# A change to a kernel

A Trainium2 kernel in raw Bass. Each change is traced through the code before it is run; then its result is given, and at the end why.

## The inputs

From the reference program:

~~~python
kernel_name = 'mk_flamingo_gated_d1_seqx_r2_3d3e7c'
~~~

The reference program's inputs, by name, type and shape:

~~~text
x: float32 [8, 224, 1024]
ctx_2048: float32 [8, 750, 1024]
g_xattn: float32 [1]
g_ffn: float32 [1]
L0_xattn_Wq: float32 [1024, 1024]
L0_xattn_Wk: float32 [1024, 1024]
L0_xattn_Wv: float32 [1024, 1024]
L0_ffn_w1: float32 [2816, 1024]
L0_ffn_w2: float32 [2816, 1024]
L0_ffn_w3: float32 [1024, 2816]
~~~

## The kernel

This version passes the check below. Parts that the changes do not touch are left out, as marked.

~~~python
from contextlib import ExitStack
import concourse.bass as bass
from concourse import mybir
ALU = mybir.AluOpType
ACT = mybir.ActivationFunctionType
AX_X = mybir.AxisListType.X
F32 = mybir.dt.float32
F32R = mybir.dt.float32r
F16 = mybir.dt.float16
BF16 = mybir.dt.bfloat16
P = 128
B, S, D = 8, 224, 1024
SK = 750
NH, DH = 32, 32
F = 2816
KC = D // P
TOK = B * S
NT = TOK // P
KT, KW = 6, 125
G, HG = 4, 8
GC = HG * DH
U = G * B
NQ = 4 * KT
VW = 2 * DH + 1
NC = B * KT
CB = 12
# ... lines 27 to 31 left out
HD2 = 2 * DH
RING = 7
LT = S // 2
QW = LT + P
# ... lines 36 to 41 stand in the diff
NSP = 2 * FJ
HB = FJ * 256
MP = 2 * P
NM = TOK // MP
# ... lines 46 to 53 left out
def wait(eng, sem, n):
    if not isinstance(n, int) or n > 0:
        eng.wait_ge(sem, n)
def flamingo_kernel(nc, x_d, ctx_d, wq_d, wkv_d, wffn_d, gates_d, out_d):
# ... lines 58 to 61 left out
    hid_d = nc.dram_tensor("hidden", [P, FJ, TOK], F32, kind="Internal").ap()
    top = ExitStack()
    def sem(name):
        return top.enter_context(nc.semaphore(name))
    def sb(scope, name, shape, dt):
        return scope.enter_context(nc.sbuf_tensor(name, shape, dt))
    with top:
# ... lines 69 to 76 left out
        tanhs = sb(top, "tanhs", [P, 2], F32)
        gsum = sb(top, "gsum", [P, 2 * WPAIRS], F32)
        gmat = sb(top, "gmat", [P, 3], F32)
        thr = sb(top, "thr", [P, 3, 3], F32)
        oraw = sb(top, "oraw", [P, 2, 2, HG, VW], F32)
# ... lines 82 to 97 left out
        unsc = sb(top, "unsc", [P, G, B], F32)
# ... lines 99 to 105 left out
        ps = top.enter_context(nc.psum_tensor("ps", [P, 8, 512], F32))
        def bank(b, dt=F32):
            v = ps[:, b, :]
            return v if dt == F32 else v.bitcast(dt)
# ... lines 110 to 115 stand in the diff
        wkp = [sb(ab, f"wk{g}", [P, 2, KC, 512], F16) for g in range(G - 1)]
        wqraw_scope = ExitStack()
        wqraw = sb(wqraw_scope, "wqraw", [P, KC, 512], F32)
        wqraw_scope.close()
        wkp.append(sb(ab, f"wk{G - 1}", [P, 2, KC, 512], F16))
        early = ExitStack()
        cstream = sb(early, "cstream", [P, 4, KC, KW], F32)
        cjunk = sb(early, "cjunk", [P, D], BF16)
        wjunk = sb(early, "wjunk", [P, 2, 512], BF16)
        xn = sb(early, "xn", [P, D], F32)
        sb(early, "early_unused", [P, ((RING - 1) * 2 * KC * P * 2 - 4 * KC * KW * 4 - D * 2 - 2 * 512 * 2 - D * 4) // 2], F16)
        qsq = sb(early, "qsq", [P, 16, DH], F32)
        qhat = sb(early, "qhat", [P, 16, DH], F32)
        early.close()
# ... lines 130 to 152 left out
        plo = sb(pb, "plo", [P, 6, 2, QW], F16)
        ksq = sb(pb, "ksq", [P, HG, DH], F32)
        khat = sb(pb, "khat", [P, HG, DH], F32)
        knat = sb(pb, "knat", [P, 2, HG, 4, DH], F16)
        gbuf = sb(pb, "gbuf", [P, D], F32)
        pb.close()
        ab.close()
        pc = ExitStack()
        xT = [sb(pc, "xT0", [P, 2, BLK, 4, CW], F16)]
        wraw = [None, sb(pc, "wraw1", [P, 2, D], F32)]
        sb(pc, "pc_unused", [P, HB + FJ * D + FJ * 2 * MP - 2 * BLK * 4 * CW - 4 * D], F16)
        wraw[0] = sb(pc, "wraw0", [P, 2, D], F32)
        wneg = sb(pc, "wneg", [P, D], BF16)
        w12q = sb(pc, "w12q", [P, 2, 2, KC, P], BF16)
# ... lines 167 to 184 stand in the diff
        wq_in = [sem(f"wq_in{i}") for i in range(KC)]
        wqhi_ready = sem("wqhi_ready"); wqlo_ready = sem("wqlo_ready")
        x_in = [sem(f"x_in{i}") for i in range(2)]
        mv_ready = sem("mv_ready"); vep_ready = sem("vep_ready")
# ... lines 189 to 213 left out
        pool_step = sem("pool_step"); att_ready = sem("att_ready")
# ... lines 215 to 222 left out
        xnTa_ready = sem("xnTa_ready"); xnTd_ready = sem("xnTd_ready")
        w_in = [sem(f"w_in{i}") for i in range(3)]
        wneg_ready = sem("wneg_ready"); wquant_ready = sem("wquant_ready")
# ... lines 226 to 232 stand in the diff
        sg_ready = [sem(f"sg_ready{i}") for i in range(2)]; hf_ready = [sem(f"hf_ready{i}") for i in range(2)]
        hid_saved = [sem(f"hid_saved{i}") for i in range(2)]
        hid_in = [sem(f"hid_in{i}") for i in range(2)]
        x1_in = [sem(f"x1_in{i}") for i in range(2)]
        y_ready = sem("y_ready"); ob_ready = sem("ob_ready")
        out_saved = [sem(f"out_saved{i}") for i in range(2)]
# ... lines 239 to 241 left out
        def units(eng, unit):
            for u in range(U):
                unit(u, u % 2, min(u, 2), u // G, u % G)
            unit(U, 0, U, None, None)
# ... lines 246 to 259 left out
        def block_pair(b, q):
            rows = ca[0:LT, (2 * b + q % 2) % 4, :]
            return rows[:, HD:D] if q == 3 else rows
        def pair_width(q):
            return HD if q == 3 else D
# ... lines 265 to 268 left out
        def splits(u, t):
            if u == 0 and t < KT - 1:
                return [t + 1]
            if u % G == G - 1 and u < U - 1:
# ... lines 273 to 279 stand in the diff
        P1, P5, P6, P3, P7, P2, P4 = range(1, 8)
        T1, T2, T3, T4 = range(1, 5)
# ... lines 282 to 287 stand in the diff
            return (k - U) * NQ + r if k >= U else -1
        def stream_tiles(i, c):
            n = 4 * (i - 1) + 2 * c
            return (n, n + 1) if 0 <= n < NC else ()
        def chunk_at(i):
            return CHUNK_STEPS.index(i) if i in CHUNK_STEPS else None
# ... lines 294 to 308 left out
        def phase_b_over(eng):
            eng.wait_ge(pv_done, NQ * U)
            eng.wait_ge(o_ready, 8 * U)
        block = top.enter_context(nc.Block())
        @block.sync
        def _(sp):
# ... lines 315 to 380 left out
            def turn_x(ld, parts=(0, 1)):
                b, q = ld // 4, ld % 4
                n = pair_width(q) // HD
                cols = slice(b % (B // 2) * LT, b % (B // 2) * LT + LT)
# ... lines 385 to 407 left out
            def unit_b(u, par, k, b, g):
# ... lines 409 to 464 left out
                if k == U:
                    turn_k(U - 1, 4)
                    turn_k(U - 1, 5)
                    sp.wait_ge(kv_ready, KT * U)
# ... lines 469 to 475 left out
                    cn_save(4 * B - 5)
            for u in range(U):
                unit_b(u, u % 2, min(u, 2), u // G, u % G)
            unit_b(U, 0, U, None, None)
# ... lines 480 to 483 left out
            def save_hid(n, half):
                c, j = n // FJ, n % FJ
                sp.wait_ge(hf_ready[half], n + 1)
# ... lines 487 to 494 stand in the diff
                             ).then_inc(w12_saved[j % 2], 16)
            def load_w12(j):
                sp.wait_ge(h_ready, product(FJ + j - 2, P4))
                sp.wait_ge(t_ready, combo(FJ + j - 2, T4))
                sp.dma_start(w12q[:, j % 2, :, :, :].rearrange("p m k n -> p m (k n)"), w12_d[j, :, :, :]
                             ).then_inc(w12_in[j % 2], 16)
            def load_w3(j):
                wait(sp, w3_ready, j - 1)
                sp.dma_start(wraw[0][:, j % 2, :], wffn_d[FJ + j // 2, :, j % 2, :]).then_inc(w3_in[j % 2], 16)
            save_w12(0)
            later = list(range(2 * B, 4 * B - 4))
# ... lines 506 to 525 left out
            for half in range(2):
                save_hid(FJ - 1, half)
            load_w12(1)
            for n in range(FJ, NSP):
                j = n - FJ
                if j:
                    for half in range(2):
                        save_hid(n - 1, half)
# ... lines 534 to 545 stand in the diff
            for i in range(2):
                sp.wait_ge(hid_saved[i], 16 * NSP)
            sp.wait_ge(w3_ready, FJ)
# ... lines 549 to 576 stand in the diff
        def _(pool):
            pool.memset(ident[:, :], 0.0).then_inc(pool_step, 1)
            pool.memset(identh[:, :], 0.0).then_inc(pool_step, 1)
            pool.memset(ones[:, :], 1.0).then_inc(consts_ready, 1)
# ... lines 581 to 589 left out
            def x_rstd(i, par):
                pool.wait_ge(mv_ready, i + 1)
                wait(pool, xrs_ready, i)
                pool.tensor_tensor(vep[:, :], bag[:, par, 1:2], lneps[:, :], ALU.add).then_inc(vep_ready, 1)
# ... lines 594 to 596 left out
            def q_rstd(h):
                pool.wait_ge(qss_ready, h + 1)
                wait(pool, qrs_ready, h)
                pool.tensor_tensor(qms[:, :], qss[:, :], rmseps[:, :], ALU.add).then_inc(qms_ready, 1)
# ... lines 601 to 635 left out
            def attend_out(a, par, qt):
                n = LT
                o = oraw[0:n, par, qt, :, :]
                done = a * 8 + 4 * qt
# ... lines 640 to 710 left out
        def _(act):
# ... lines 712 to 719 left out
            for n in range(2 * KC):
                kc, cols = n % KC, slice(512 * (n // KC), 512 * (n // KC) + 512)
# ... lines 722 to 745 left out
            def half(h, c):
# ... lines 747 to 756 left out
            def step_a(i, par, last):
                first = isinstance(i, int) and i == 0
# ... lines 759 to 787 left out
            def unit_b(u, par, k, b, g):
                for r in range(NQ):
# ... lines 790 to 815 left out
                    if j == 3 and behind(k, t, 1):
# ... lines 817 to 820 left out
                        act.activation(knat[0:KW, pt, :, 0::2, :], khat[0:KW, :, :].unsqueeze(2).to_broadcast([KW, HG, 2, DH]),
                                       ACT.Copy).then_inc(khi_ready, 1)
# ... lines 823 to 827 left out
                    if (r - OLAG) % 6 == 0 and attends(k, r, OLAG):
# ... lines 829 to 831 left out
                        if w == 0:
                            wait(act, att_ready, (u - 2) * 2)
                            if k == 1:
                                act.wait_ge(wssq_ready, WQ * G)
                        for qt in range(2):
                            c0 = 2 * VW * qt
                            act.activation(oraw[0:LT, op, qt, 2 * pr:2 * pr + 2, :],
                                           bank(6 + pr % 2)[0:LT, c0:c0 + 2 * VW].rearrange(
                                               "p (h d) -> p h d", d=VW), ACT.Copy).then_inc(o_ready, 1)
# ... lines 841 to 864 left out
            def gate(n, half):
                wait(act, hf_ready[half], n)
                if half == 0:
                    act.wait_ge(c11_ready, n + 1)
                else:
# ... lines 870 to 892 stand in the diff
                    gate(n - 1, 0)
                for i in range(1, 4):
                    keep(n, i)
# ... lines 896 to 907 stand in the diff
                dve.wait_ge(x_in[par], (i - par) * 8 + 16)
                wait(dve, mv_ready, i)
                wait(dve, xn_ready, i - 1)
# ... lines 911 to 914 left out
            def x_norm2(i, par):
                dve.wait_ge(xrs_ready, i + 1)
                wait(dve, xT_ready, i)
                dve.tensor_scalar(xn[:, :], xraw[:, par, :], bag[:, par, 0:1], xrs[:, par, :], ALU.subtract,
                                  ALU.mult).then_inc(xn_ready, 1)
            def x_low(i, par):
                dve.wait_ge(xhi_ready, i + 1)
                dve.tensor_tensor(xlo[:, par, :], ps[:, 0:2, :].rearrange("p b n -> p (b n)"),
                                  xhi[:, par, :].bitcast(F32), ALU.subtract).then_inc(xlo_ready, 1)
# ... lines 924 to 927 left out
            for n in range(2 * KC):
                kc, cols = n % KC, slice(512 * (n // KC), 512 * (n // KC) + 512)
# ... lines 930 to 932 left out
                dve.tensor_tensor(wqlo[:, kc, cols], wqraw[:, kc, :], wqhi[:, kc, cols].bitcast(F32),
                                  ALU.subtract).then_inc(wqlo_ready, 1)
# ... lines 935 to 940 left out
            def w_norm(g, sums):
                dve.wait_ge(wsum_ready, g + 1)
                dve.tensor_reduce(wsum[:, g:g + 1], sums, AX_X, ALU.add).then_inc(wfr_step, 1)
# ... lines 944 to 946 left out
            def w_tables(g):
                dve.wait_ge(wsc_ready, g + 1)
                dve.scalar_tensor_tensor(out=winv[:, g:g + 1], in0=wfr[:, g:g + 1], scalar=1.0 / V_UNIT,
                                         in1=wsc[:, g:g + 1], op0=ALU.mult, op1=ALU.mult).then_inc(wtab_step, 1)
# ... lines 951 to 955 left out
            def ctx_norms(n):
                dve.wait_ge(csum_ready, n + 1)
                dve.tensor_scalar(cfr[:, CB * n:CB * n + CB], bank(5)[:, 256 + CB * n:256 + CB * n + CB], SQ_MIN, SQ_UNIT,
                                  ALU.max, ALU.mult).then_inc(cfr_ready, 1)
            def ctx_tables(n):
                cols, bs = slice(CB * n, CB * n + CB), slice(2 * n, 2 * n + 2)
# ... lines 962 to 964 left out
                dve.tensor_tensor(cinv[:, cols], cfr[:, cols], csc[:, cols], ALU.mult).then_inc(ctab_step, 1)
# ... lines 966 to 995 left out
            def step_a(i, par, last):
                first = isinstance(i, int) and i == 0
# ... lines 998 to 1036 left out
            def ln_stats(i):
                x1 = ca[0:LT, i % 4, :]
                dve.wait_ge(att_ready, (G * (i // 2) + G - 1) * 2 + i % 2 + 1)
# ... lines 1040 to 1050 left out
            def negative(src, m):
                wait(dve, wquant_ready, quantised["w12"])
                wait(dve, w3_ready, quantised["w3"])
                dve.tensor_scalar(wneg[:, :], src, thr[:, 2, m:m + 1], None, ALU.is_lt).then_inc(wneg_ready, 1)
            def ternary(dst, src, m, done):
                dve.wait_ge(wneg_ready, sum(quantised.values()) + 1)
                dve.scalar_tensor_tensor(out=dst, in0=src, scalar=thr[:, 1, m:m + 1], in1=wneg[:, :],
                                         op0=ALU.is_gt, op1=ALU.subtract).then_inc(done, 1)
            quantised = {"w12": 0, "w3": 0}
            def quantise_low(j, m):
                if m == 0:
                    dve.wait_ge(w_in[j % 3], 32 * (j // 3 + 1))
                negative(wraw[j % 3][:, m, :], m)
            def quantise_high(j, m):
                s = j % 2
                if m == 0:
                    wait(dve, w12_saved[s], 16 * (j // 2))
                    if j >= 2:
                        dve.wait_ge(h_ready, product(j - 2, P4))
                        dve.wait_ge(t_ready, combo(j - 2, T4))
                ternary(w12q[:, s, m, :, :].rearrange("p k n -> p (k n)"), wraw[j % 3][:, m, :], m, wquant_ready)
                quantised["w12"] += 1
            def quantise(j, m):
                quantise_low(j, m)
# ... lines 1075 to 1085 stand in the diff
                    dve.wait_ge(wquant_ready, 2 * n + 2)
                else:
                    dve.wait_ge(w12_in[n % 2], 16 * ((n - FJ) // 2 + 1))
                if n >= 2:
                    dve.wait_ge(h_ready, product(n - 2, P4))
                dve.tensor_tensor(t[:, 0, :, :], w[:, 1, 0:4, :], w[:, 0, 0:4, :], ALU.subtract).then_inc(t_ready, 1)
            def combo_b(n):
                w, t = w12q[:, n % 2, :, :, :], wT[:, n % 2, :, :, :]
                dve.wait_ge(t_ready, combo(n, T1))
                dve.tensor_tensor(t[:, 2, :, :], w[:, 1, 4:8, :], t[:, 0, :, :], ALU.subtract).then_inc(t_ready, 1)
            def combo_c(n):
                w, t = w12q[:, n % 2, :, :, :], wT[:, n % 2, :, :, :]
                dve.tensor_tensor(t[:, 1, :, :], w[:, 1, 4:8, :], w[:, 1, 0:4, :], ALU.subtract).then_inc(t_ready, 1)
            def combo_d(n):
                w, t = w12q[:, n % 2, :, :, :], wT[:, n % 2, :, :, :]
                dve.wait_ge(t_ready, combo(n, T2))
                dve.tensor_tensor(t[:, 3, :, :], w[:, 0, 4:8, :], t[:, 2, :, :], ALU.subtract).then_inc(t_ready, 1)
# ... lines 1103 to 1111 left out
            def thresholds():
# ... lines 1113 to 1116 left out
                dve.tensor_scalar(thr[:, 1, :], thr[:, 0, :], 0.5, None, ALU.mult).then_inc(thr_step, 1)
                dve.tensor_scalar(thr[:, 2, :], thr[:, 0, :], -0.5, None, ALU.mult).then_inc(thr_step, 1)
                dve.wait_ge(thr_step, 3)
            def unit_b(u, par, k, b, g):
                for r in range(NQ):
# ... lines 1122 to 1132 left out
                    if j == 0 and behind(k, t, 2):
                        dve.wait_ge(khi_ready, Tb)
                        dve.tensor_tensor(knat[0:KW, 1 - pt, :, 1::2, :],
                                          khat[0:KW, :, :].unsqueeze(2).to_broadcast([KW, HG, 2, DH]),
                                          knat[0:KW, 1 - pt, :, 0::2, :], ALU.subtract).then_inc(klo_ready, 1)
                    if j == 0 and behind(k, t, 1):
                        dve.wait_ge(ksq_ready, Tb + 1)
                        wait(dve, krs_ready, Tb)
                        dve.tensor_reduce(kss[0:KW, :], ksq[0:KW, :, :], AX_X, ALU.add).then_inc(kss_ready, 1)
# ... lines 1142 to 1153 left out
                    if j == 2 and behind(k, t, 1):
                        dve.wait_ge(krs_ready, Tb + 1)
                        wait(dve, klo_ready, Tb)
                        dve.scalar_tensor_tensor(
                            out=khat[0:KW, :, :], in0=bank(pt)[0:KW, 0:GC].rearrange("p (h d) -> p h d", d=DH),
                            scalar=ROOT, in1=krs[0:KW, :].unsqueeze(2).to_broadcast([KW, HG, DH]),
                            op0=ALU.mult, op1=ALU.mult).then_inc(khat_ready, 1)
# ... lines 1161 to 1171 left out
                    if attends(k, r, SHIFT + 1):
                        e = r - SHIFT - 1
                        dve.wait_ge(phi_ready, (u - 1) * NQ + e + 1)
                        dve.tensor_tensor(plo[0:KW, e % 6, :, 0:S],
                                          pf[0:KW, e % 6, :].rearrange("p (t n) -> p t n", t=2),
                                          phi[0:KW, e % 6, :, 0:S], ALU.subtract).then_inc(plo_ready, 1)
# ... lines 1178 to 1183 left out
                    if k == U and r == 20:
                        combo_b(0)
                    if k == U and r == 21:
                        combo_c(0)
                    if k == U and r == 22:
# ... lines 1189 to 1192 left out
                    if j == 0:
                        for bb, n in ln_at(u, t, LN_NORM):
                            ln_norm(2 * bb + n)
# ... lines 1196 to 1206 stand in the diff
                dve.tensor_tensor(hf[:, n % 2, half, :], hf[:, n % 2, half, :], sg[:, half, :], ALU.mult
                                  ).then_inc(hf_ready[half], 1)
            def sums(n):
                b0 = 4 * (n % 2)
                dve.wait_ge(h_ready, product(n, P3))
# ... lines 1212 to 1214 left out
                dve.tensor_tensor(hf[:, n % 2, 0, :], bank(b0 + 1)[:, 0:CW], kept[:, n % 2, 2, :], ALU.add
                                  ).then_inc(c12_ready, 1)
                dve.wait_ge(kept_ready, 4 * n + 4)
                dve.tensor_tensor(hf[:, n % 2, 1, :], kept[:, n % 2, 3, :], kept[:, n % 2, 1, :], ALU.add
                                  ).then_inc(c22_ready, 1)
                dve.wait_ge(h_ready, product(n, P2))
# ... lines 1221 to 1226 stand in the diff
                if n:
                    for half in range(2):
                        gated(n - 1, half)
# ... lines 1230 to 1233 left out
                if n + 1 < NSP:
                    combos(n + 1)
                sums(n)
                if n in LATE_STATS:
# ... lines 1238 to 1264 stand in the diff
            def x_transpose(i):
                pe.wait_ge(xn_ready, i + 1)
                wait(pe, xlo_ready, i)
                for kc in range(KC):
                    mm = pe.transpose(ps[:, kc // 4, (kc % 4) * P:(kc % 4) * P + P],
                                      xn[:, kc * P:kc * P + P], ident[:, :])
                mm.then_inc(xT_ready, 1)
            def q_half(h, i, par, c, first):
                pe.wait_ge(xlo_ready, i + 1)
                wait(pe, qhat_ready, h - 3)
                for kc in range(KC):
                    if first:
                        pe.wait_ge(wqlo_ready, KC * c + kc + 1)
                    cols = slice(512 * c, 512 * c + 512)
                    for n, (a, w) in enumerate(((xhi, wqhi), (xhi, wqlo), (xlo, wqhi))):
                        mm = pe.matmul(bank(q_bank(h)), a[:, par, kc * P:kc * P + P], w[:, kc, cols],
                                       start=(kc == 0 and n == 0), stop=(kc == KC - 1 and n == 2))
                mm.then_inc(q_ready, 1)
# ... lines 1283 to 1290 left out
            def step_a(i, par, last):
                first = isinstance(i, int) and i == 0
                for c in range(2):
                    q_half(2 * i + c, i, par, c, first)
                    if c == 0:
                        wait(pe, cfr_ready, sum(n < i for n in CHUNK_STEPS))
                        wait(pe, wfr_step, 2 * sum(n < i for n in W_A_SUMS))
# ... lines 1298 to 1304 left out
            def block_product(n, bk, blk, weights, first):
                x = xT[n // FJ]
                for kc in range(4):
                    for part in range(2):
                        mm = pe.matmul(bank(4 * (n % 2) + bk)[:, 0:CW], weights[:, kc, :], x[:, part, blk, kc, :],
                                       start=(first and kc == 0 and part == 0), stop=(kc == 3 and part == 1),
                                       skip_group_check=not first)
                mm.then_inc(h_ready, 1)
            def superpiece(n):
# ... lines 1314 to 1318 left out
                if n % FJ == 0:
                    for bb in range(n // FJ * (B // 2), n // FJ * (B // 2) + B // 2):
                        pe.wait_ge(xt_in[bb], 16 * 8)
# ... lines 1322 to 1341 left out
            def unit_b(u, par, k, b, g):
                for r in range(NQ):
# ... lines 1344 to 1352 left out
                    if projects(k):
# ... lines 1354 to 1362 left out
                        for kc in (2 * j, 2 * j + 1):
                            for m, (a, w) in enumerate(((0, 0), (0, 1), (1, 0))):
                                mm = pe.matmul(bank(pt)[:, :], cpair[:, n % RING, a, kc, :], wkp[g][:, w, kc, :],
                                               start=(kc == 0 and m == 0), stop=(kc == KC - 1 and m == 2))
                        if j == 3:
                            mm.then_inc(kv_ready, 1)
                    if attends(k, r, SHIFT):
# ... lines 1370 to 1381 left out
                        for n in range(2):
                            kt = 2 * c + n
                            mm = pe.matmul(bank(3 + e % 3)[0:KW, S * n:S * n + S],
                                           kst[:, ap, hd, P * kt:P * kt + KW], qT[:, ap, hd, :],
                                           start=True, stop=True)
                        mm.then_inc(s_ready, 1)
                    if attends(k, r, SHIFT + LAG):
# ... lines 1389 to 1394 left out
                        pair = hd // 2
# ... lines 1396 to 1400 left out
                        for qt, q in enumerate(QCOLS):
                            c0 = 2 * VW * qt + VW * (hd % 2)
                            o = bank(6 + pair % 2)
                            for n in range(2):
                                kt = 2 * c + n
                                mm = pe.matmul(o[:, c0:c0 + VW], phi[0:KW, sl, n, q], val[0:KW, vp, kt, hd, :],
                                               start=(e % 6 == 0 and qt == 0 and n == 0), stop=False,
                                               skip_group_check=True)
                                mm = pe.matmul(o[:, c0 + DH:c0 + VW], plo[0:KW, sl, n, q],
                                               val[0:KW, vp, kt, hd, DH:VW], start=False,
                                               stop=(e % 6 == 5 and n == 1), skip_group_check=True)
                        mm.then_inc(pv_done, 1)
                    if j == 1 and behind(k, t, 2):
                        if w_late(u) and t == W_B_SUM[u]:
                            w_sum(w_late(u), bank(2)[:, 256:256 + WQ])
            units(pe, unit_b)
            phase_b_over(pe)
            pe.wait_ge(p_ready, U * NQ)
            pe.wait_ge(khat_ready, KT * U)
            pe.wait_ge(v3_ready, KT * U + 1)
            pe.wait_ge(thr_step, 3)
            for n in range(NSP):
                superpiece(n)
# ... lines 1424 to 1450 stand in the diff
    from concourse.bass_utils import run_bass_kernel_spmd
    def c(a):
        return np.ascontiguousarray(a)
    wkv = np.concatenate([np.asarray(L0_xattn_Wk), np.asarray(L0_xattn_Wv)], axis=0)
    wkv = wkv.reshape(G, GC, 2, KC, P).transpose(0, 4, 3, 2, 1).reshape(G, P, KC, 512)
    w12 = [np.asarray(w).reshape(FJ, P, KC, P).transpose(0, 3, 2, 1).reshape(FJ, P, D)
           for w in (L0_ffn_w1, L0_ffn_w2)]
    w3 = np.asarray(L0_ffn_w3).T.reshape(FJ, P, D)
    wffn = np.stack([*w12, w3]).reshape(WPAIRS, 2, P, D).transpose(0, 2, 1, 3)
    arrays = {
        "in_x": c(np.asarray(x).reshape(NT, P, D)),
        "in_ctx": c(np.asarray(ctx_2048).reshape(B * KT, KW, KC, P).transpose(0, 3, 2, 1)),
        "in_wq": c(np.asarray(L0_xattn_Wq).reshape(D, KC, P).transpose(2, 1, 0)),
# ... lines 1464 to 1473 left out
~~~

## The check

Each version is built for the chip and then run in the instruction-level simulator with its race detector on. The run must end, and the outputs must be finite and agree with the reference within bounds. A version can fail by a data race, a semaphore race, a deadlock, NaN or inf, wrong values, a read of memory that it has not written, or a refusal by the build. The simulator fills memory that was never written with NaN and refuses most reads of bytes that still belong to an earlier tile. The race detector takes semaphore waits and drains, with what follows from them, as order. Queue order serves between TensorE's matmuls and transposes, except in the row-tile case below; on another engine it does not order a compute instruction's write after an earlier compute instruction's read, whatever the distance. It also counts as data races, when nothing orders them, two engines on one PSUM bank and 32-partition quadrant, reads included; two matmuls from different row tiles of one tiling mode into one bank and quadrant; and two Pool instructions in which different Q7 cores both read or both write the same 16 partitions, the cores being counted from each operand's start partition. A wait on an engine's compute instruction covers its earlier compute instructions. Most reads of SBUF or PSUM bytes last written under another tensor's name are refused, padding included.

## Change 1, to the kernel above

~~~diff
--- before.py
+++ after.py
@@ -36,6 +36,7 @@
 QCOLS = (slice(0, P), slice(LT, QW))
 NL = TOK // LT
 FJ = F // P
+FH = FJ // 2
 BLK = 7
 HD = D // 2
 CW = TOK // 4
@@ -110,6 +111,10 @@
         wkraw_scope = ExitStack()
         wkraw = sb(wkraw_scope, "wkraw", [P, KC, 512], F32)
         wkraw_scope.close()
+        first_scope = ExitStack()
+        raw00 = sb(first_scope, "raw00", [P, FH, MP], F32)
+        first_pair = sb(first_scope, "first_pair", [P, 2, FH, P], F16)
+        first_scope.close()
         ca = sb(top, "ca", [P, 4, D], F32)
         cn = sb(top, "cn", [P, 2, D], F16)
         ab = ExitStack()
@@ -167,18 +172,17 @@
         wT = sb(pc, "wT", [P, 2, 4, 4, P], BF16)
         xT.append(sb(pc, "xT1", [P, 2, BLK, 4, CW], F16))
         kept = sb(pc, "kept", [P, 2, 4, CW], F32)
-        c11 = sb(pc, "c11", [P, 2, CW], F32)
-        sg = sb(pc, "sg", [P, 2, CW], F32)
         hf = sb(pc, "hf", [P, 2, 2, CW], F32)
         wraw.append(sb(pc, "wraw2", [P, 2, D], F32))
         pc.close()
         pd = ExitStack()
-        w3q = sb(pd, "w3q", [P, FJ, D], BF16)
-        hid0 = sb(pd, "hid0", [P, FJ, 2, MP], F16)
-        hraw = sb(pd, "hraw", [P, FJ // 2, MP], F32)
-        hid = (hid0, sb(pd, "hid1", [P, FJ, 2, MP], F16))
+        w3b = sb(pd, "w3b", [P, 7, FH, 512], BF16)
+        raw1 = sb(pd, "raw1", [P, 2, FH, MP], F32)
+        pairs = sb(pd, "pairs", [P, 10, 2, FH, P], F16)
         x1b = sb(pd, "x1b", [P, 2, D], F32)
         ob = sb(pd, "ob", [P, 2, D], F32)
+        sb(pd, "pd_unused", [P, 1536], F16)
+        raw01 = sb(pd, "raw01", [P, FH, MP], F32)
         pd.close()
         consts_ready = sem("consts_ready")
         gates_in = sem("gates_in"); tanh_ready = sem("tanh_ready")
@@ -226,7 +230,8 @@
         w12_saved = [sem(f"w12_saved{i}") for i in range(2)]
         w12_in = [sem(f"w12_in{i}") for i in range(2)]
         w3_in = [sem(f"w3_in{i}") for i in range(2)]; w3_ready = sem("w3_ready")
-        xt_in = [sem(f"xt_in{i}") for i in range(B)]; hraw_in = sem("hraw_in"); hlo2_ready = sem("hlo2_ready"); hhi2_ready = sem("hhi2_ready")
+        xt_in = [sem(f"xt_in{i}") for i in range(B)]; hraw_in = [sem(f"hraw_in{i}") for i in range(2)]; hlo2_ready = sem("hlo2_ready"); hhi2_ready = sem("hhi2_ready")
+        hsum_ready = sem("hsum_ready"); w3t_ready = sem("w3t_ready"); y_kept = sem("y_kept"); ysum_ready = sem("ysum_ready")
         t_ready = sem("t_ready"); kept_ready = sem("kept_ready")
         c11_ready = sem("c11_ready"); c12_ready = sem("c12_ready"); c22_ready = sem("c22_ready")
         h_ready = sem("h_ready")
@@ -273,7 +278,7 @@
                 return [(u // G + 1) * KT + t]
             return []
         LATE_STATS, LATE_NORM, LATE_LOW = (0, 1), (2, 3), (4, 5, 6, 7)
-        EARLY_SPLIT = (FJ + 8, FJ + 12)
+        EARLY_SPLIT = FJ + 12
         X_EARLY = {U - 3: ((0, 0), (1, 0)), U - 2: ((2, 0), (3, 0), (0, 1)), U - 1: ((1, 1), (2, 1))}
         def x_early(u, slot):
             return [(4 * slot + q, part) for q, part in X_EARLY.get(u, ())]
@@ -282,6 +287,27 @@
         KEPT = ((P1, 0), (P5, 1), (P6, 0), (P7, 0))
         def product(n, which):
             return 7 * n + which
+        HI_LO = A11, S1, A22, A12, S2, S3, S4 = range(1, 8)
+        B11, B21, B22, W1, W2, W3, W4 = 0, 2, 3, 1, 4, 5, 6
+        Y_PRODUCTS = ((A11, B11, 0), (S1, W1, 1), (S2, W2, 0), (S4, B22, 1), (S3, W3, 0), (A12, B21, 2), (A22, W4, 0))
+        Y_OF = {a: n + 1 for n, (a, _, _) in enumerate(Y_PRODUCTS)}
+        def raw(m, which):
+            tt, ch = {A11: (0, 0), S3: (0, 0), A12: (0, 1), S4: (0, 1), S1: (1, 0), A22: (1, 1), S2: (1, 1)}[which]
+            half = (raw00, raw01)[ch][:, :, :] if m % 2 == 0 else raw1[:, ch, :, :]
+            return half[:, :, P * tt:P * tt + P]
+        def pair_of(m, which):
+            if which == A11:
+                return first_pair[:, :, :, :] if m % 2 == 0 else pairs[:, 0, :, :, :]
+            if which in (S1, A22, A12):
+                return pairs[:, 1 + 2 * (which - S1) + m % 2, :, :, :]
+            return pairs[:, 7 + which - S2, :, :, :]
+        def pair_uses(m, which):
+            m0 = m - (2 if which in (A11, S1, A22, A12) else 1)
+            return 7 * m0 + Y_OF[which] if m0 >= 0 else 0
+        c11, sg = (oraw.rearrange("p a q h v -> p (a q h v)")[:, 2 * CW * i:2 * CW * i + 2 * CW].rearrange(
+            "p (k n) -> p k n", k=2) for i in range(2))
+        def kept_y(i):
+            return oraw.rearrange("p a q h v -> p (a q h v)")[:, 512 * i:512 * i + 512]
         def combo(n, which):
             return 4 * n + which
         def tail_step(k, r):
@@ -487,8 +513,9 @@
                 sp.dma_start(hid_d[:, j, :].rearrange("p (b h r) -> p b h r", h=2, r=LT)[:, 4 * c:4 * c + 4, half, :],
                              hf[:, n % 2, half, :].rearrange("p (b r) -> p b r", r=LT)).then_inc(hid_saved[n % 2], 16)
             def load_hraw(m, ch):
-                wait(sp, hlo2_ready, 2 * m + ch)
-                sp.dma_start(hraw[:, :, :], hid_d[:, FJ // 2 * ch:FJ // 2 * ch + FJ // 2, m * MP:m * MP + MP]).then_inc(hraw_in, 16)
+                wait(sp, hlo2_ready, 7 * (m - 1))
+                dst = (raw00, raw01)[ch][:, :, :] if m % 2 == 0 else raw1[:, ch, :, :]
+                sp.dma_start(dst, hid_d[:, FH * ch:FH * ch + FH, m * MP:m * MP + MP]).then_inc(hraw_in[ch], 16)
             def save_w12(j):
                 sp.wait_ge(wquant_ready, 2 * j + 2)
                 sp.dma_start(w12_d[j, :, :, :], w12q[:, j % 2, :, :, :].rearrange("p m k n -> p m (k n)")
@@ -534,12 +561,12 @@
                 if j >= 1 and j + 1 < FJ:
                     load_w12(j + 1)
                     load_w3(j + 1)
-                if n == EARLY_SPLIT[0] - 2:
+                if n == EARLY_SPLIT - 6:
                     for i in range(2):
                         sp.wait_ge(hid_saved[i], 16 * FJ)
                     sp.wait_ge(wquant_ready, 2 * FJ)
                     load_hraw(0, 0)
-                if n == EARLY_SPLIT[0] + 2:
+                if n == EARLY_SPLIT - 2:
                     load_hraw(0, 1)
             for half in range(2):
                 save_hid(NSP - 1, half)
@@ -549,28 +576,25 @@
             def load_x1(m, tt):
                 sp.dma_start(x1b[:, tt, :], x1_d[bass.ds(m * MP + tt * P, P), :]).then_inc(x1_in[tt], 16)
             def save_out(m, tt):
-                sp.wait_ge(ob_ready, m * 2 + tt + 1)
+                sp.wait_ge(ob_ready, 4 * m + 3 + tt)
                 sp.dma_start(out_d[bass.ds(m * MP + tt * P, P), :], ob[:, tt, :]).then_inc(out_saved[tt], 16)
-            load_hraw(1, 0)
+            for s in (c11_ready, c12_ready, c22_ready):
+                sp.wait_ge(s, NSP)
+            for s in sg_ready:
+                sp.wait_ge(s, NSP)
             sp.wait_ge(h_ready, product(NSP - 1, P4))
+            for ch in range(2):
+                load_hraw(1, ch)
             for tt in range(2):
                 load_x1(0, tt)
-            load_hraw(1, 1)
-            def step_d(m, par, more_x1, more_hid):
-                if more_hid:
-                    load_hraw(m + 2, 0)
+            for m in range(NM):
+                if m + 2 < NM:
+                    for ch in range(2):
+                        load_hraw(m + 2, ch)
                 for tt in range(2):
                     save_out(m, tt)
-                    if more_x1:
+                    if m + 1 < NM:
                         load_x1(m + 1, tt)
-                if more_hid:
-                    load_hraw(m + 2, 1)
-            step_d(0, 0, True, True)
-            for pair in range(2):
-                for s in range(2):
-                    step_d(pair * 2 + (s + 1), 1 - s, True, True)
-            step_d(NM - 2, 1, True, False)
-            step_d(NM - 1, 0, False, False)
             for tt in range(2):
                 sp.wait_ge(out_saved[tt], 16 * NM)
         @block.gpsimd
@@ -870,23 +894,25 @@
                     act.wait_ge(h_ready, product(n, P4))
                 act.activation(sg[:, half, :], c11[:, n % 2, :] if half == 0 else bank(4 * (n % 2))[:, 0:CW], ACT.Sigmoid
                                ).then_inc(sg_ready[half], 1)
-            def hidden_high(m, ch):
-                rows = slice(FJ // 2 * ch, FJ // 2 * ch + FJ // 2)
-                act.wait_ge(hraw_in, 16 * (2 * m + ch + 1))
-                if m == 0 and ch == 0:
-                    act.wait_ge(h_ready, product(FJ - 1, P4))
-                if m == 1 and ch == 0:
-                    act.wait_ge(h_ready, product(NSP - 1, P4))
-                    act.wait_ge(t_ready, combo(NSP - 1, T4))
-                    act.wait_ge(w3_ready, FJ)
-                if m >= 2:
-                    act.wait_ge(y_ready, 2 * m - 2)
-                act.activation(hid[m % 2][:, rows, 0, :], hraw[:, :, :], ACT.Copy).then_inc(hhi2_ready, 1)
+            def hidden_high(m, which):
+                if which in (A11, A22, A12):
+                    act.wait_ge(hraw_in[0 if which == A11 else 1], 16 * (m + 1))
+                elif which == S3:
+                    act.wait_ge(hsum_ready, 4 * m + 1)
+                else:
+                    act.wait_ge(hsum_ready, 4 * m + {S1: 2, S2: 3, S4: 4}[which])
+                wait(act, y_ready, pair_uses(m, which))
+                act.activation(pair_of(m, which)[:, 0, :, :], raw(m, which), ACT.Copy).then_inc(hhi2_ready, 1)
+            def keep_y(m, i):
+                act.wait_ge(y_ready, 7 * m + (1, 2, 3, 5)[i])
+                wait(act, ob_ready, 4 * (m - 1) + (3, 2, 1, 2)[i])
+                act.activation(kept_y(i), bank(4 * (m % 2) + (0, 1, 0, 0)[i]), ACT.Copy).then_inc(y_kept, 1)
             def keep(n, i):
                 act.wait_ge(h_ready, product(n, KEPT[i][0]))
                 if n >= 2:
                     act.wait_ge((c11_ready, c22_ready, c12_ready, c22_ready)[i], n - 1)
                 act.activation(kept[:, n % 2, i, :], bank(4 * (n % 2) + KEPT[i][1])[:, 0:CW], ACT.Copy).then_inc(kept_ready, 1)
+            act.wait_ge(att_ready, 2 * U)
             for n in range(NSP):
                 keep(n, 0)
                 if n:
@@ -896,12 +922,33 @@
                 gate(n, 1)
                 if n in LATE_LOW:
                     ln_high(B - 1, LATE_LOW.index(n))
-                if n in EARLY_SPLIT:
-                    hidden_high(0, EARLY_SPLIT.index(n))
+                if n == EARLY_SPLIT:
+                    hidden_high(0, A11)
             gate(NSP - 1, 0)
-            for m in range(1, NM):
-                for ch in range(2):
-                    hidden_high(m, ch)
+            act.wait_ge(h_ready, product(NSP - 1, P4))
+            act.wait_ge(w3_ready, FJ)
+            for s in (c11_ready, c22_ready, c12_ready):
+                act.wait_ge(s, NSP)
+            for s in hf_ready:
+                act.wait_ge(s, NSP)
+            for which in HI_LO[1:]:
+                hidden_high(0, which)
+            for m in range(NM):
+                more = m + 1 < NM
+                keep_y(m, 0)
+                if more:
+                    for which in (A11, S1, A22):
+                        hidden_high(m + 1, which)
+                keep_y(m, 1)
+                if more:
+                    hidden_high(m + 1, A12)
+                keep_y(m, 2)
+                if more:
+                    hidden_high(m + 1, S2)
+                keep_y(m, 3)
+                if more:
+                    hidden_high(m + 1, S3)
+                    hidden_high(m + 1, S4)
         @block.vector
         def _(dve):
             def x_norm(i, par):
@@ -1075,11 +1122,26 @@
                 quantise_high(j, m)
             def quantise_w3(j):
                 dve.wait_ge(w3_in[j % 2], 16 * (j // 2 + 1))
-                negative(wraw[0][:, j % 2, :], 2)
+                src = wraw[0][:, j % 2, :]
+                negative(src, 2)
                 if j == 0:
                     dve.wait_ge(h_ready, product(FJ - 1, P4))
-                ternary(w3q[:, j, :], wraw[0][:, j % 2, :], 2, w3_ready)
+                dve.wait_ge(wneg_ready, sum(quantised.values()) + 1)
+                b0, jj = (B11, j) if j < FH else (B21, j - FH)
+                dve.scalar_tensor_tensor(out=w3b[:, b0:b0 + 2, jj, :], in0=src.rearrange("p (c n) -> p c n", c=2),
+                                         scalar=thr[:, 1, 2:3], in1=wneg.rearrange("p (c n) -> p c n", c=2),
+                                         op0=ALU.is_gt, op1=ALU.subtract).then_inc(w3_ready, 1)
                 quantised["w3"] += 1
+                dve.wait_ge(w3_ready, j + 1)
+                if j < FH:
+                    dve.tensor_tensor(w3b[:, W1, jj, :], w3b[:, W1, jj, :], w3b[:, B11, jj, :], ALU.subtract).then_inc(w3t_ready, 1)
+                    return
+                done = FH + 3 * jj
+                dve.wait_ge(w3t_ready, done)
+                dve.tensor_tensor(w3b[:, W2, jj, :], w3b[:, B22, jj, :], w3b[:, W1, jj, :], ALU.subtract).then_inc(w3t_ready, 1)
+                dve.wait_ge(w3t_ready, done + 1)
+                dve.tensor_tensor(w3b[:, W3, jj, :], w3b[:, W2, jj, :], w3b[:, B11, jj, :], ALU.subtract).then_inc(w3t_ready, 1)
+                dve.tensor_tensor(w3b[:, W4, jj, :], w3b[:, B21, jj, :], w3b[:, W2, jj, :], ALU.subtract).then_inc(w3t_ready, 1)
             def combo_a(n):
                 w, t = w12q[:, n % 2, :, :, :], wT[:, n % 2, :, :, :]
                 if n < FJ:
@@ -1196,11 +1258,25 @@
             units(dve, unit_b)
             dve.wait_ge(tanh_ready, 1)
             phase_b_over(dve)
-            def hidden_low(m, ch):
-                rows = slice(FJ // 2 * ch, FJ // 2 * ch + FJ // 2)
-                dve.wait_ge(hhi2_ready, 2 * m + ch + 1)
-                dve.tensor_tensor(hid[m % 2][:, rows, 1, :], hraw[:, :, :], hid[m % 2][:, rows, 0, :], ALU.subtract
-                                  ).then_inc(hlo2_ready, 1)
+            def hidden_low(m, which):
+                dve.wait_ge(hhi2_ready, 7 * m + which)
+                p = pair_of(m, which)
+                dve.tensor_tensor(p[:, 1, :, :], raw(m, which), p[:, 0, :, :], ALU.subtract).then_inc(hlo2_ready, 1)
+            def hidden_sum(m, which):
+                if which == S3:
+                    dve.wait_ge(hlo2_ready, 7 * m + A11)
+                    dve.tensor_tensor(raw(m, S3), raw(m, A11), raw(m, S1), ALU.subtract).then_inc(hsum_ready, 1)
+                if which == S1:
+                    dve.wait_ge(hsum_ready, 4 * m + 1)
+                    dve.wait_ge(hraw_in[1], 16 * (m + 1))
+                    dve.tensor_tensor(raw(m, S1), raw(m, S1), raw(m, A22), ALU.add).then_inc(hsum_ready, 1)
+                if which == S2:
+                    dve.wait_ge(hlo2_ready, 7 * m + A22)
+                    dve.tensor_tensor(raw(m, S2), raw(m, A22), raw(m, S3), ALU.subtract).then_inc(hsum_ready, 1)
+                if which == S4:
+                    dve.wait_ge(hsum_ready, 4 * m + 3)
+                    dve.wait_ge(hlo2_ready, 7 * m + A12)
+                    dve.tensor_tensor(raw(m, S4), raw(m, A12), raw(m, S2), ALU.subtract).then_inc(hsum_ready, 1)
             def gated(n, half):
                 dve.wait_ge(sg_ready[half], n + 1)
                 dve.wait_ge((c12_ready, c22_ready)[half], n + 1)
@@ -1221,6 +1297,7 @@
                 wait(dve, sg_ready[0], n - 1)
                 dve.tensor_tensor(c11[:, n % 2, :], bank(b0 + 2)[:, 0:CW], kept[:, n % 2, 0, :], ALU.add
                                   ).then_inc(c11_ready, 1)
+            dve.wait_ge(att_ready, 2 * U)
             for n in range(NSP):
                 if n + 1 < FJ:
                     quantise(n + 1, 0)
@@ -1238,27 +1315,68 @@
                     ln_stats(NL - 2 + LATE_STATS.index(n))
                 if n in LATE_NORM:
                     ln_norm(NL - 2 + LATE_NORM.index(n))
-                if n in EARLY_SPLIT:
-                    hidden_low(0, EARLY_SPLIT.index(n))
+                if n == EARLY_SPLIT:
+                    hidden_low(0, A11)
+                    hidden_sum(0, S3)
+                    hidden_sum(0, S1)
             for half in range(2):
                 gated(NSP - 1, half)
-            for ch in range(2):
-                hidden_low(1, ch)
-            def result(m, par, first):
-                for tt in range(2):
-                    dve.wait_ge(y_ready, m * 2 + tt + 1)
-                    dve.wait_ge(x1_in[tt], m * 16 + 16)
-                    if not first:
-                        dve.wait_ge(out_saved[tt], m * 16)
-                    b0 = 4 * par + 2 * tt
-                    dve.scalar_tensor_tensor(out=ob[:, tt, :], in0=ps[:, b0:b0 + 2, :].rearrange("p b n -> p (b n)"),
-                                             scalar=tanhs[:, 1:2], in1=x1b[:, tt, :], op0=ALU.mult,
-                                             op1=ALU.add).then_inc(ob_ready, 1)
+            def result(m, tt, c, first, value):
+                dve.wait_ge(x1_in[tt], m * 16 + 16)
+                if first:
+                    wait(dve, out_saved[tt], m * 16)
+                cols = slice(512 * c, 512 * c + 512)
+                dve.scalar_tensor_tensor(out=ob[:, tt, cols], in0=value, scalar=tanhs[:, 1:2], in1=x1b[:, tt, cols],
+                                         op0=ALU.mult, op1=ALU.add).then_inc(ob_ready, 1)
+            def result_12(m):
+                dve.wait_ge(y_ready, 7 * m + 4)
+                dve.wait_ge(y_kept, 4 * m + 3)
+                dve.tensor_tensor(kept_y(2), bank(4 * (m % 2) + 1), kept_y(2), ALU.add).then_inc(ysum_ready, 1)
+                dve.wait_ge(ysum_ready, 3 * m + 1)
+                result(m, 0, 1, True, kept_y(2))
+            def result_22(m):
+                dve.wait_ge(y_kept, 4 * m + 4)
+                dve.tensor_tensor(kept_y(3), kept_y(3), kept_y(1), ALU.add).then_inc(ysum_ready, 1)
+                dve.wait_ge(ysum_ready, 3 * m + 2)
+                result(m, 1, 1, True, kept_y(3))
+            def result_11(m):
+                dve.wait_ge(y_ready, 7 * m + 6)
+                dve.tensor_tensor(kept_y(0), bank(4 * (m % 2) + 2), kept_y(0), ALU.add).then_inc(ysum_ready, 1)
+                dve.wait_ge(ysum_ready, 3 * m + 3)
+                result(m, 0, 0, False, kept_y(0))
+            def result_21(m):
+                dve.wait_ge(y_ready, 7 * m + 7)
+                result(m, 1, 0, False, bank(4 * (m % 2)))
+            hidden_low(0, S1)
+            hidden_low(0, A22)
+            hidden_sum(0, S2)
+            hidden_low(0, A12)
+            hidden_low(0, S2)
+            hidden_sum(0, S4)
+            hidden_low(0, S3)
+            hidden_low(0, S4)
             for m in range(NM):
-                result(m, m % 2, m == 0)
-                if m + 2 < NM:
-                    for ch in range(2):
-                        hidden_low(m + 2, ch)
+                more = m + 1 < NM
+                if m:
+                    result_21(m - 1)
+                if more:
+                    hidden_low(m + 1, A11)
+                    hidden_sum(m + 1, S3)
+                    hidden_sum(m + 1, S1)
+                    hidden_low(m + 1, S1)
+                    hidden_low(m + 1, A22)
+                    hidden_sum(m + 1, S2)
+                    hidden_low(m + 1, A12)
+                result_12(m)
+                if more:
+                    hidden_low(m + 1, S2)
+                result_22(m)
+                if more:
+                    hidden_sum(m + 1, S4)
+                    hidden_low(m + 1, S3)
+                    hidden_low(m + 1, S4)
+                result_11(m)
+            result_21(NM - 1)
         @block.tensor
         def _(pe):
             pe.wait_ge(consts_ready, 7)
@@ -1424,27 +1542,27 @@
             pe.wait_ge(w3_ready, FJ)
             for s in (c11_ready, c12_ready, sg_ready[1]):
                 pe.wait_ge(s, NSP - 1)
-            def result(m, par, first):
-                pe.wait_ge(hlo2_ready, 2 * m + 2)
-                for tt in range(2):
-                    if not first:
-                        pe.wait_ge(ob_ready, m * 2 + tt - 3)
-                    for c in range(2):
-                        for j in range(FJ):
-                            for part in range(2):
-                                mm = pe.matmul(bank(4 * par + 2 * tt + c),
-                                               hid[par][:, j, part, P * tt:P * tt + P],
-                                               w3q[:, j, 512 * c:512 * c + 512],
-                                               start=(j == 0 and part == 0), stop=(j == FJ - 1 and part == 1))
+            pe.wait_ge(w3t_ready, 4 * FH)
+            def result(m):
+                b0 = 4 * (m % 2)
+                wait(pe, ob_ready, 4 * (m - 1))
+                for n, (a, blk, bk) in enumerate(Y_PRODUCTS):
+                    pe.wait_ge(hlo2_ready, 7 * m + a)
+                    if n in (2, 3, 4, 6):
+                        pe.wait_ge(y_kept, 4 * m + {2: 1, 3: 2, 4: 3, 6: 4}[n])
+                    first = n in (0, 1, 5)
+                    pair = pair_of(m, a)
+                    for jj in range(FH):
+                        for part in range(2):
+                            mm = pe.matmul(bank(b0 + bk), pair[:, part, jj, :], w3b[:, blk, jj, :],
+                                           start=(first and jj == 0 and part == 0), stop=(jj == FH - 1 and part == 1),
+                                           skip_group_check=not first)
                     mm.then_inc(y_ready, 1)
-            result(0, 0, True)
+            result(0)
             for s in (c11_ready, c12_ready, sg_ready[1]):
                 pe.wait_ge(s, NSP)
-            result(1, 1, True)
-            result(2, 0, False)
-            for pair in range(1, NM // 2):
-                result(pair * 2 + 1, 1, False)
-                result(pair * 2 + 2, 0, False)
+            for m in range(1, NM):
+                result(m)
 def kernel(x, ctx_2048, g_xattn, g_ffn, L0_xattn_Wq, L0_xattn_Wk, L0_xattn_Wv, L0_ffn_w1, L0_ffn_w2, L0_ffn_w3):
     import numpy as np
     import concourse.bacc as bacc
~~~

### Trace

1. The hunks, in order.
- FH = 11.
- raw00 (11264 B) and first_pair (5632 B) are laid under ca and the start of cn.
- c11 and sg leave pc. pd becomes w3b, raw1, pairs, x1b, ob, a pad and raw01.
- hraw_in becomes two semaphores, indexed by ch. hsum_ready, w3t_ready, y_kept and ysum_ready are new.
- EARLY_SPLIT = 34. The helper block adds raw, pair_of, pair_uses and kept_y, and views c11/sg inside oraw.
- SP: load_hraw has a new wait and destination; there are new tail waits and a loop over NM = 7.
- ACT: hidden_high works per operand, and keep_y is new.
- DVE: w3 blocks and W1 to W4, sums S1 to S4, four result functions.
- PE: seven products per m on banks b0..b0+2.

2. Does the layout fit, and which old bytes does it cover? In pc: xT0 0–50176, wraw1 to 58368, pad (10240 fp16) to 78848, wraw0 to 87040, wneg to 89088, w12q to 97280, wT to 105472, xT1 to 155648, kept to 169984, hf to 177152, wraw2 to 185344. In pd: w3b 7·11·512·2 = 78848, raw1 to 101376, pairs to 157696, x1b to 165888, ob to 174080, pad to 177152, raw01 to 188416. The old pd plus nothing else, or old pc at 192512, was larger. There is room.

3. Are the overlaid bytes idle? w3b covers xT0, wraw1 and the pad. The j = 0 write follows `dve.wait_ge(h_ready, product(FJ - 1, P4))`, and `negative` waits for wquant_ready. raw01 is loaded at n = 32, after SP's `wait_ge(wquant_ready, 2 * FJ)`, so wraw2 is finished. raw1 and x1b are loaded after w3_ready FJ, c11/c12/c22/sg at NSP and the last P4. hf's saves were waited at `16 * NSP`. Pairs are written by ACT after the last P4 and the c11/c22/c12 waits. These orders hold.

4. raw00 over ca: load_hraw(0, 0) is issued at n = 28. Just before it, load_w12(7) waited h_ready of product 27. PE reaches that only after waiting xt_in for bb 4–7 at n = 22, so the turns are over, and with them the reads of ca and cn that made their rows. The x1 saves out of ca are in left-out lines and cannot be judged here.

5. oraw: 2·2·8·65 = 2080 fp32. c11 and sg need 1792 and kept_y needs 2048. All are under oraw's own name. `act.wait_ge(att_ready, 2 * U)` and the DVE twin put Pool's readers first. Before keep_y, ACT waits c11_ready and hf_ready at NSP, which ends c11's and sg's use.

6. Is the algebra right? raw(S3) = A11 − A21 and raw(S1) = A21 + A22. raw(S2) = A22 − S3, which is S1 − A11. S4 = A12 − S2. W1 = B12 − B11, W2 = B22 − W1, W3 = W2 − B11 = B22 − B12, W4 = B21 − W2. Bank 0 holds P1, then + S2W2, then + S3W3, then + A22W4, which is C21. Bank 1 holds S1W1, then + S4B22. C12 adds kept 2, C22 is kept 3 + kept 1, and C11 is bank 2 + kept 0. These are Winograd's formulas. The small integers are exact in bf16.

7. PSUM: product n = 2 waits y_kept 4m+1, n = 3 waits 4m+2, n = 4 waits 4m+3 and n = 6 waits 4m+4. So ACT's reads end before PE writes that bank again. PE's start of m waits ob_ready 4(m−1), covering every DVE read of m−2's banks of the same parity. `start` appears only in each bank's first product; the later ones find their bits set and add. On the Trainium skill's PSUM page, a matmul without first_mm adds where the bit is set, as needed here.

8. Counts and cycles: the highs on ACT and the lows on DVE both go A11, S1, A22, A12, S2, S3, S4, matching 1..7. hsum goes S3, S1, S2, S4, matching 1..4. w3t ends at 11 + 33 = 44 = `4 * FH`. keep_y(m, 0) needs ob 4(m−1)+3, given at the end of DVE's iteration m−1, which needs nothing of ACT later than ACT's iteration m−1. No cycle appears. save_out at 4m+3 and 4m+4 matches the order 12, 22, 11, 21.

9. hraw_in: how many loads can be in flight on one semaphore? Both parities of m increment the same one: `.then_inc(hraw_in[ch], 16)`, with the reader at `16 * (m + 1)`. The only guard is `wait(sp, hlo2_ready, 7 * (m - 1))`.
- Loads 0 and 1: SP waits sg_ready and c11_ready at NSP before load 1. By then ACT at n = 34 has waited hraw_in[0] at 16, and DVE's hidden_sum(0, S1) has waited hraw_in[1] at 16. They are ordered.
- Loads 1 and 2: load_hraw(1, ch) has guard 0. Two load_x1 with no wait follow. Then SP's m = 0 iteration issues load_hraw(2, ch) after hlo2_ready ≥ 7 only.

10. Does hlo2_ready 7 imply that load 1 has landed? The seventh low is hidden_low(0, S4), issued by DVE before its m loop. It waits hhi2 7, ACT's hidden_high(0, S4). These depend on hsum of m = 0 and hraw_in at 16, never on 32. ACT first waits hraw_in[0] ≥ 32 in hidden_high(1, A11), after keep_y(0, 0), later than all of that. So nothing orders load 2 after load 1's completion.

11. Consequence: hraw_in[0] may hold 16 plus some increments of load 1 and some of load 2, and ACT's wait for 32 can pass before load 1 is whole. The Trainium skill's DMA page describes exactly this: two DMAs in flight sharing a semaphore let early engine completions of the second fill the count, and the same queue gives no completion order. The middle trip repeats it: load 3 waits hlo2 14, lows of m = 1, while load 2 is first waited at 48 in m = 2's highs. The same holds for hraw_in[1], and up to load 6.

12. Do other DMA semaphores share this? x1_in[tt] reloads only after save_out waited for ob_ready, whose producer waited the earlier x1_in. out_saved[tt] is waited by `result(..., True, ...)` before the next ob write. Both close; only hraw_in remains open.

13. Weighing: the layout, algebra, PSUM order and counts hold on the printed lines. The fault is hraw_in indexed by half alone while two buffers per half allow two loads in flight. It is met at m = 1, where the wait for 32 has two unordered sets of increments. The data placed in separate buffers does not conflict by itself, so the forecast is a semaphore race.

Verdict before the run: it fails with a semaphore race (chance of passing: 10 in 100).

### Result

The version failed with a semaphore race.

~~~text
SemaphoreRace: SP (I-1618) increments semaphore 225:hraw_in0 from 32 to 48 and is not ordered after Activation (I-12395)'s wait for it >= 32, which can be met by SP (I-1613) (incremented it to 32) and also by this update: on hardware the wait may pass after either.
~~~

## Trying a fix

Steps 9 to 11 found it: I-1618 is `load_hraw(2, 0)`, I-1613 is `load_hraw(1, 0)`, and I-12395 is the wait for 32 in `hidden_high(1, A11)`. SP must see the previous load's full count before issuing the next on either `hraw_in`.

~~~diff
--- before.py
+++ after.py
@@ -515,4 +515,5 @@
             def load_hraw(m, ch):
                 wait(sp, hlo2_ready, 7 * (m - 1))
+                wait(sp, hraw_in[ch], 16 * m)
                 dst = (raw00, raw01)[ch][:, :, :] if m % 2 == 0 else raw1[:, ch, :, :]
                 sp.dma_start(dst, hid_d[:, FH * ch:FH * ch + FH, m * MP:m * MP + MP]).then_inc(hraw_in[ch], 16)
~~~

Each load's increments now follow the full count of the earlier loads on that semaphore, so the waits by ACT and DVE cannot count a mixture. The DMA awaited was issued earlier by SP, so no cycle is added; no semaphore or space is needed. The two buffers per half stay. The printed phase D orders and counts close, but overlays that rest on left-out lines, and values, were not all exercised before the first failure. Chance of passing: 85 in 100.

The patched version passed the check.

The pass confirms the cure; the patched version was not run on a chip. It adds more order than needed: two loads of one half can no longer be in flight together, and SP waits until the earlier one has landed, though both buffers stay. "SP must see the previous load's full count" is false as a must: a semaphore for each buffer and half would order the counts too, though whether two more semaphores are free is not printed.

## Why change 1 failed

The DMA page of the Trainium skill gives the rule: when two DMAs in flight share a semaphore, the second's early engine completions can fill the first's count. Before the change, one `hraw_in` was safe because `wait(sp, hlo2_ready, 2 * m + ch)` let a load start only when every earlier load had been split. A chip could read stale `raw1` (not run).

The trace in hindsight. The first forecast was right, and steps 9 to 11 decided it. Step 2 is false in "The old pd plus nothing else, or old pc at 192512, was larger": the old pd sums to 45056 + 22528 + 11264 + 22528 + 8192 + 8192 = 117760 B, below the new 188416. Only the old pc, 192512, is larger, so room still follows. Step 4 left the x1 saves open because their lines are left out; the patched version, unchanged there, passed the check. In step 10, "later than all of that" holds for ACT's own instructions but not for DVE's last low: `keep_y(0, 0)` needs only the first product, so ACT may reach its wait for 32 before `hidden_low(0, S4)` has run. That low does not depend on the wait, so the step's conclusion stands.

To carry over. When a load gains a second buffer, check whether its completion semaphore is still shared: if a reader waits for the earlier load's count alone, the guard on the next load must imply that the earlier load's count is complete or its wait has passed, or each in-flight slot needs its own semaphore.
